# A change to a kernel

A Trainium2 kernel in raw Bass. Each change is traced through the code before it is run; then its result is given, and at the end why.

## The inputs

From the reference program:

~~~python
kernel_name = 'mk_adj_ffn_d1_adj_r2_0c1cb7'
~~~

The reference program's inputs, by name, type and shape:

~~~text
x: float32 [8192, 128]
adj: float32 [8192, 8192]
L0_gnn_W: float32 [128, 128]
L0_ffn_W_fx: float32 [512, 128]
L0_ffn_b_fx: float32 [512]
L0_ffn_W_x: float32 [512, 128]
L0_ffn_b_x: float32 [512]
L0_ffn_W_slice: float32 [64, 64]
L0_ffn_b_slice: float32 [64]
L0_ffn_temperature: float32 [1, 8, 1, 1]
L0_ffn_hy_in_w: float32 [1168, 512]
L0_ffn_hy_conv_w: float32 [640, 3]
L0_ffn_hy_conv_b: float32 [640]
L0_ffn_hy_dt_bias: float32 [8]
L0_ffn_hy_A_log: float32 [8]
L0_ffn_hy_D: float32 [8]
L0_ffn_hy_fcD_w: float32 [8, 512]
L0_ffn_hy_norm_w: float32 [512]
L0_ffn_hy_out_w: float32 [512, 512]
L0_ffn_out_w: float32 [128, 512]
L0_ffn_out_b: float32 [128]
~~~

## The kernel

This version passes the check below. Parts that the changes do not touch are left out, as marked.

~~~python
from collections import namedtuple
from contextlib import ExitStack, contextmanager
import concourse.bass as bass
from concourse import mybir
ALU = mybir.AluOpType
ACT = mybir.ActivationFunctionType
AX = mybir.AxisListType
F32 = mybir.dt.float32
F32R = mybir.dt.float32r
P = 128
D = 128
CH = 512
T4 = CH // P
RING = 4
H = 8
HD = 64
G = 64
HG = H * G
INNER = H * HD
NS = 64
CONV = INNER + 2 * NS
KW = 3
PROJ = 2 * INNER + 2 * NS + 2 * H
LN_EPS = 1e-5
EXP_MAX = 88.0
DECAY_MIN = -1.0e4
Chunk = namedtuple("Chunk", "n m J k last")
Seg = namedtuple("Seg", "rounds chunks")
class Steps:
    def __init__(self, sem, names):
        self.sem, self.names = sem, names.split()
    def value(self, name, rnd=0):
        return rnd * len(self.names) + self.names.index(name) + 1
def wait_step(eng, steps, name, rnd=0):
    eng.wait_ge(steps.sem, steps.value(name, rnd))
# ... lines 36 to 45 left out
def plan_first_reading(blocks):
    plan, n, m = [], 0, 0
    groups = blocks // RING
    for K in range(blocks):
# ... lines 50 to 58 left out
        segs, k = [], 0
        for part in parts:
            looped = len(parts) > 1 and part is parts[1]
            chunks = []
# ... lines 63 to 74 left out
def plan_second_reading(blocks, n, m):
    plan = []
    for I in reversed(range(blocks - 1)):
        a, b = divmod(I, RING)
        segs = []
        straight = RING - 1 - b
        if straight:
            segs.append(Seg(1, [Chunk(n + i, m + i, I + 1 + i, i, False) for i in range(straight)]))
# ... lines 83 to 88 left out
        for k in parts:
            if k:
                segs.append(Seg(k, [Chunk(n + i, m + i, RING * (a + 1 + done) + i, straight + RING * done + i if k == 1 else None, False)
                                    for i in range(RING)]))
                n, m, done = n + RING * k, m + RING * k, done + k
        plan.append((I, segs))
    return plan, n, m
def gnn_slice_ffn(nc, x, adj, gnn_W, W_fx, b_fx, W_x, b_x, W_slice, b_slice, temperature, in_w, conv_w,
                  conv_b, dt_bias, A_log, Dp, fcD_w, norm_w, hy_out_w, out_w, out_b, out):
    N = x.shape[0]
    BL = N // CH
    TILES = N // P
    first_plan, n1, m1 = plan_first_reading(BL)
    second_plan, n2, m2 = plan_second_reading(BL, n1, m1)
    contracted_at = {}
    for segs in first_plan:
        for seg in segs:
            for r in range(seg.rounds):
# ... lines 107 to 112 stand in the diff
    SLICE_ALONE = TILES - 6
    LATE = SLICE_ALONE - 3
    M0 = m1
    N0 = n1
    def sliced(m_base):
        i = m_base - M0
        k = i // 2
        return k if i > 0 and i % 2 == 1 and k < SLICE_ALONE else None
    with ExitStack() as ctx:
        def sb(name, shape, dt=F32):
            return ctx.enter_context(nc.sbuf_tensor(name, shape, dt))
        def psum(name, shape):
            return ctx.enter_context(nc.psum_tensor(name, shape, F32))
        def sem(name):
            return ctx.enter_context(nc.semaphore(name))
        turned = [psum(f"turned{i}", [P, 2 * CH]) for i in range(2)]
        acc = psum("acc", [P, CH])
        bank_a = psum("bank_a", [P, CH])
        bank_b = psum("bank_b", [P, CH])
        bank_c = psum("bank_c", [P, CH])
# ... lines 133 to 135 left out
        sup = sb("sup", [P, TILES, D])
# ... lines 137 to 143 left out
        lnx = sb("lnx", [P, T4, D])
        lnxT = sb("lnxT", [P, CH])
        logit = sb("logit", [P, 2, HG])
        expd = sb("expd", [P, 2, HG])
        sw = sb("sw", [P, 2, HG])
        w_raw = sw
        in_wT = sb("in_wT", [P, INNER // P, PROJ])
        hy_outT = sb("hy_outT", [P, INNER // P, INNER])
        W_fxT = sb("W_fxT", [P, INNER])
        out_wT = sb("out_wT", [P, INNER // P, D])
        fcD_T = sb("fcD_T", [P, INNER // P, H])
        gnn_WT = sb("gnn_WT", [P, D])
        W_logT = sb("W_logT", [P, HG])
        b_log = sb("b_log", [P, HG])
        ident = sb("ident", [P, P])
        ones = sb("ones", [P, 1])
        row_st = lnxT
        nat = lnx
# ... lines 162 to 166 left out
        mv = sb("mv", [P, T4, 2])
        sd = sb("sd", [P, T4])
        rstd4 = sb("rstd4", [P, T4])
# ... lines 170 to 175 stand in the diff
        mx = sb("mx", [P, H])
        neg_mx = sb("neg_mx", [P, 2, H])
        den = sb("den", [P, 2, H])
        rden = sb("rden", [P, 2, H])
        sw_sum = sb("sw_sum", [P, HG])
        temp = sb("temp", [P, H])
        rtemp = sb("rtemp", [P, H])
        bsl = sb("bsl", [P, G])
        out_bc = sb("out_bc", [P, 1])
        sw_dram = nc.dram_tensor("sw_dram", [N, HG], F32, kind="Internal").ap()
# ... lines 186 to 194 left out
        row_done = sem("row_done")
# ... lines 196 to 198 left out
        logits_in = sem("logits_in")
# ... lines 200 to 203 left out
        prep_v = Steps(sem("prep_v"), "stats aggr eps rstd norm")
        prep_a = Steps(sem("prep_a"), "sqrt")
        prep_t = Steps(sem("prep_t"), "support")
        deg_v = Steps(sem("deg_v"), "rows one inv scaled")
        deg_a = Steps(sem("deg_a"), "sqrt")
        fin_v = Steps(sem("fin_v"), "add relu x1 stats aggr eps")
        fin_t = Steps(sem("fin_t"), "turned")
# ... lines 211 to 216 left out
        sm_done = Steps(sem("sm_done"), "bias max neg")
# ... lines 218 to 220 left out
        sw_done = Steps(sem("sw_done"), "weights total")
# ... lines 222 to 224 left out
        set_v = Steps(sem("set_v"), "tmax tinv bx_wide wslT wlog blog_sum blog")
        set_t = Steps(sem("set_t"), "wslT wlog blog")
        units = [("in", in_w[r * P:min((r + 1) * P, PROJ), :], min(P, PROJ - r * P),
                  in_wT[:, :, r * P:min((r + 1) * P, PROJ)]) for r in range(-(-PROJ // P))]
        units += [("ho", hy_out_w[r * P:(r + 1) * P, :], P, hy_outT[:, :, r * P:(r + 1) * P])
                  for r in range(INNER // P)]
# ... lines 231 to 237 left out
        for K in range(BL):
            if K + 1 < BL:
                c_uses.append(("x", K + 1))
# ... lines 241 to 248 stand in the diff
        supf = sup[:, :, :].rearrange("p t d -> p (t d)")
        regions = [[ap, 0, size] for ap, size in (
            (supf, TILES * D), (logit[:, :, :].rearrange("p a g -> p (a g)"), 2 * HG),
            (expd[:, :, :].rearrange("p a g -> p (a g)"), 2 * HG))]
        def tmp(parts, *shape):
# ... lines 254 to 256 left out
            region = next(r for r in regions if r[1] + size <= r[2])
# ... lines 258 to 262 left out
        L = G
        KC = INNER // P
        TTs = tmp(P, HG)
        snorm = tmp(L, H)
        snorm_e = tmp(L, H)
        rsnorm = tmp(L, H)
        b_fx_w = sb("b_fx_w", [L, INNER])
        norm_ww = sb("norm_ww", [L, INNER])
        st_b = tmp(L, H, HD)
        st_s = st_b
        u_tok = tmp(L, INNER)
        uT = tmp(P, KC, L)
        z_tok = tmp(L, INNER)
        z_e = tmp(L, INNER)
        z_1 = z_e
        gate = tmp(L, INNER)
        CK = KC + 2
        cpad = tmp(P, CK, L + 2)
        cva = tmp(P, CK, L)
        cvb = tmp(P, CK, L)
        cvc = tmp(P, CK, L)
        cve = tmp(P, CK, L)
        xT = tmp(P, CK, L)
        conv_ws = sb("conv_ws", [P, CK, KW])
        conv_bs = sb("conv_bs", [P, CK])
        Cpad = tmp(NS, L + 2)
        x_tok = tmp(L, INNER)
        dtr = tmp(L, 2, H)
        dta = tmp(L, 2, H)
        dtb = tmp(L, 2, H)
        dtc = tmp(L, 2, H)
        dtd = tmp(L, 2, H)
        dtm = tmp(L, 2, H)
        dt = tmp(L, 2, H)
        dec = tmp(L, 2, H)
        decm = tmp(L, 2, H)
        dt_bw = sb("dt_bw", [L, H])
        a_lw = sb("a_lw", [L, H])
        a_cl = tmp(L, H)
        a_ex = tmp(L, H)
        Dw = sb("Dw", [L, H])
        seg_rhs = [tmp(L, H, L) for _ in range(2)]
        dec_e = [tmp(L, H, L) for _ in range(2)]
        cb = [tmp(L, L) for _ in range(2)]
        cbh = [tmp(L, H, L) for _ in range(2)]
        dmix = dec_e
        dsum = dec_e[0]
        fcd = tmp(L, H)
        xf = u_tok.rearrange("p (h c) -> p h c", h=H)
        y_s = z_tok
        yg = ygn = ygw = y_s
        ygs = sb("ygs", [L, 1])
        ygm = sb("ygm", [L, 1])
        ygq = sb("ygq", [L, 1])
        ygr = sb("ygr", [L, 1])
        ygT = tmp(P, KC, L)
# ... lines 319 to 331 stand in the diff
        y_out = [sem(f"y_out{i}") for i in range(2)]
        o_col = logit
        y_row = expd
# ... lines 335 to 341 left out
        fin_m = [m1] + [segs[-1].chunks[-1].m + RING * (segs[-1].rounds - 1) + 1 for _, segs in second_plan]
        fin_xt = [sum(1 for m in range(m1, fm + 1) if sliced(m) is not None) for fm in fin_m]
# ... lines 344 to 346 left out
        tiny = [
            (temp[:, :], wide(temperature.rearrange("a h b c -> (a h b c)"), P)),
            (b_xT[:, :], b_x.rearrange("(h c) -> c h", c=HD)),
            (bsl[:, :], wide(b_slice, P)),
# ... lines 351 to 353 left out
            (dt_bw[:, :], wide(dt_bias, L)),
            (a_lw[:, :], wide(A_log, L)),
            (Dw[:, :], wide(Dp, L)),
            (conv_ws[:, 0:KC, :], conv_w[0:INNER, :].rearrange("(k p) w -> p k w", p=P)),
            (conv_ws[0:NS, KC:CK, :], conv_w[INNER:CONV, :].rearrange("(k p) w -> p k w", p=NS)),
            (conv_bs[:, 0:KC], conv_b[0:INNER].rearrange("(k p) -> p k", p=P)),
            (conv_bs[0:NS, KC:CK], conv_b[INNER:CONV].rearrange("(k p) -> p k", p=NS)),
        ]
        TINY_FIRST = 3
# ... lines 363 to 365 left out
        def _(sp):
# ... lines 367 to 381 left out
            sp.dma_start(lnx[:, 1, :], gnn_W).then_inc(setup_in, 16)
            sp.dma_start(w_sl, W_slice).then_inc(setup_in, 16)
            sp.dma_start(w_x_c, W_x.rearrange("(h c) d -> c h d", c=HD)).then_inc(setup_in, 16)
            load_x(0)
            with nc.allow_non_contiguous_dma(reason="512 biases, turned"):
                for dst, src in tiny[:TINY_FIRST]:
                    sp.dma_start(dst, src).then_inc(logits_in, 16)
# ... lines 389 to 435 left out
        def _(pe):
            def turn(n, m, h, g=0):
# ... lines 438 to 441 left out
                for s in range(2):
                    for t in range(T4):
                        at = s * CH + t * P
                        col = (2 * h + s) * P
                        ins = pe.transpose(turned[h][:, at:at + P], a_ring[:, n % RING, t, col:col + P], ident[:, :])
                ins.then_inc(t_done, 1)
            def contract(m, h, first, last, g=0, stat_hi=None, stat_lo=None, into=acc):
                pe.wait_ge(lo_done, lin(2 * m + h + 1, 2 * RING, g))
                slot = 2 * (m % 2) + h
                sh = s_hi[:, m % 2] if stat_hi is None else stat_hi
                sl = s_lo[:, m % 2] if stat_lo is None else stat_lo
# ... lines 453 to 463 left out
            def chunk_sums(c, last, n_next, g=0):
                for h in range(2):
                    if n_next is not None:
# ... lines 467 to 474 stand in the diff
                    pe.wait_ge(c_copied, use)
                for t in range(T4):
                    ins = pe.transpose(bank_c[0:cols, t * P:t * P + k], src(t), ident[0:k, 0:k])
                ins.then_inc(c_filled, 1)
            def turn_x(K):
                wait_step(pe, prep_v, "norm", K)
                weights_turned(c_use(("x", K)), lambda t: lnx[:, t, :], P, P)
            def support(K):
# ... lines 483 to 485 left out
                bank = (bank_a, bank_b)[K % 2]
                for t in range(T4):
                    ins = pe.matmul(bank[:, t * D:(t + 1) * D], lnxT[:, t * P:(t + 1) * P], gnn_WT[:, :],
                                    start=True, stop=True)
                ins.then_inc(prep_t.sem, 1)
# ... lines 491 to 505 stand in the diff
                    k = units[u][2]
                    pe.wait_ge(w_landed[u % 2], 16 * (u // 2 + 1))
                    weights_turned(c_use(("w", u)), lambda t: w_raw[0:k, u % 2, t * P:(t + 1) * P], k, P)
            turn_x(0)
# ... lines 510 to 516 stand in the diff
                    with rounds(pe, seg.rounds) as g:
# ... lines 518 to 525 stand in the diff
                            if c.k == 1 and K < BL - 1:
                                support(K + 1)
                            if c.k in (1, 2):
                                turn_weights(K, c.k - 1)
            def finish(f):
# ... lines 531 to 533 left out
                else:
                    wait_step(pe, fin_v, "add", f - 1)
                    if fin_xt[f]:
                        pe.wait_ge(xtc_done, fin_xt[f])
                for t in range(T4):
                    ins = pe.transpose(bank_a[:, t * D:(t + 1) * D], row_st[:, t * P:(t + 1) * P], ident[:, :])
                ins.then_inc(fin_t.sem, 1)
            def slice_step(k, fins, g=0):
                R2 = RING // 2
                if 0 <= k < TILES:
                    pe.wait_ge(xa_done, lin(k + 1, R2, g))
                    wait_step(pe, fin_v, "add", fins - 1)
                    if k >= 1:
                        pe.wait_ge(xtc_done, lin(k, R2, g))
                    pe.transpose(bank_a[:, 0:P], xn_a[:, k % 2, :], ident[:, :]).then_inc(xt_done, 1)
                q = k - 1
                if 0 <= q < TILES:
# ... lines 551 to 553 left out
                    pe.matmul(bank_c[:, :], xnT[:, q % 2, :], W_logT[:, :], start=True, stop=True).then_inc(lg_done, 1)
                q = k - 5
                if 0 <= q < TILES:
                    pe.wait_ge(sw_done.sem, lin(sw_done.value("weights", q), 2 * R2, g))
                    pe.wait_ge(xb_done, lin(q + 1, R2, g))
                    pe.matmul(bank_b[:, :], xn_b[:, q % 2, :], sw[:, q % 2, :], start=(q == 0), stop=(q == TILES - 1),
# ... lines 560 to 567 stand in the diff
                            last = i == len(segs) - 1 and j == len(seg.chunks) - 1
                            chunk_sums(c, last, None if last and I == 0 else c.n + 1, g)
                            k = sliced(c.m)
                            if k is not None:
                                slice_step(k, fins, g)
                            if c.k == 0:
                                finish(fins)
                                fins += 1
            slice_step(SLICE_ALONE, fins)
            finish(fins)
            fins += 1
            for k in range(SLICE_ALONE + 1, SLICE_LAST + 1):
                slice_step(k, fins)
            def inc(ins):
                ins.then_inc(MIX_T.sem, 1)
            pe.wait_ge(tt_done, TILES)
            wait_step(pe, sw_done, "total", TILES - 1)
            for h in range(H):
                ins = pe.matmul(bank_a[0:G, h:h + 1], sw_sum[:, h * G:(h + 1) * G], ones[:, 0:1], start=True, stop=True)
            inc(ins)
            wait_step(pe, MIX_A, "TT")
            for h in range(H):
                ins = pe.matmul(bank_c[0:G, h * HD:(h + 1) * HD], TTs[:, h * G:(h + 1) * G],
                                W_fxT[:, h * HD:(h + 1) * HD], start=True, stop=True)
            inc(ins)
            wait_step(pe, MIX_V, "u")
            for c in range(KC):
# ... lines 595 to 600 stand in the diff
                                    uT[:, c, :], start=(c == 0), stop=(c == KC - 1))
            inc(ins)
            for k in range(2):
                for c in range(KC):
                    w0 = 2 * INNER + k * NS
# ... lines 606 to 629 stand in the diff
            inc(ins)
# ... lines 631 to 636 stand in the diff
                                start=True, stop=True)
            inc(ins)
            wait_step(pe, MIX_V, "ygw")
            for c in range(KC):
                ins = pe.transpose(bank_b[:, c * L:(c + 1) * L], ygw[:, c * P:(c + 1) * P], ident[0:L, 0:L])
            inc(ins)
            wait_step(pe, MIX_V, "ygTc")
            for k in range(KC):
                for c in range(KC):
                    ins = pe.matmul(bank_a[:, k * L:(k + 1) * L], hy_outT[:, c, k * P:(k + 1) * P], ygT[:, c, :],
                                    start=(c == 0), stop=(c == KC - 1))
            inc(ins)
            wait_step(pe, MIX_V, "bd1")
            for k in range(KC):
                ins = pe.matmul(bank_c[:, k * D:(k + 1) * D], bd[:, k, :], out_wT[:, k, :], start=True, stop=True)
            inc(ins)
            def back(r, g=0):
# ... lines 654 to 656 left out
                for t in range(T4):
                    ins = pe.transpose(bank_a[:, t * D:(t + 1) * D], o_col[:, r % 2, t * P:(t + 1) * P], ident[:, :])
# ... lines 659 to 668 left out
            wait_step(pe, MIX_V, "mlo")
# ... lines 670 to 678 left out
        def _(act):
            def high(m, h, g=0):
# ... lines 681 to 683 left out
                act.activation(hi[:, 2 * (m % 2) + h, :], turned[h][:, :], ACT.Copy).then_inc(hi_done, 1)
# ... lines 685 to 712 left out
            def save_sums(K):
                act.wait_ge(mm_done, 2 * (first_plan[K][-1].chunks[-1].m + 1))
                act.activation(rows[:, BL - 1 - K, :], acc[:, :], ACT.Copy).then_inc(row_done, 1)
# ... lines 716 to 746 left out
            def slice_step(k, g=0):
                R2 = RING // 2
                if 0 <= k < TILES:
# ... lines 750 to 752 left out
                    act.activation(xnT[:, k % 2, :], bank_a[:, 0:P], ACT.Copy).then_inc(xtc_done, 1)
                q = k - 2
                if 0 <= q < TILES:
# ... lines 756 to 758 left out
                    for h in range(H):
                        ins = act.activation(expd[:, q % 2, h * G:(h + 1) * G], logit[:, q % 2, h * G:(h + 1) * G],
                                             ACT.Exp, bias=neg_mx[:, q % 2, h:h + 1], accum_out=den[:, q % 2, h:h + 1])
                    ins.then_inc(exp_done, 1)
            for I, segs in second_plan:
                for seg in segs:
                    with rounds(act, seg.rounds) as g:
                        for c in seg.chunks:
# ... lines 767 to 769 left out
                            if c.m == M0:
                                save_sums(BL - 1)
                            k = sliced(c.m - 1)
                            if k is not None:
# ... lines 774 to 776 left out
            def inc(ins):
                ins.then_inc(MIX_A.sem, 1)
            act.wait_ge(tt_done, TILES)
# ... lines 780 to 798 stand in the diff
            inc(act.activation(ygq[:, :], ygm[:, :], ACT.Sqrt))
            wait_step(act, MIX_T, "M")
            inc(act.activation(m_hi[:, :], bank_c[:, :], ACT.Copy))
            def finish_columns(r, g=0):
# ... lines 803 to 805 left out
                act.activation(o_col[:, r % 2, :], (acc, bank_c)[r % 2][:, :], ACT.Identity, bias=out_bc[:, 0:1])\
# ... lines 807 to 820 left out
        def _(dve):
            def rest(m, h, g=0):
                dve.wait_ge(hi_done, lin(2 * m + h + 1, 2 * RING, g))
                slot = 2 * (m % 2) + h
                dve.tensor_tensor(lo[:, slot, :], turned[h][:, :], hi[:, slot, :], ALU.subtract).then_inc(lo_done, 1)
            def row_sums(c, g=0):
                dve.wait_ge(a_in[c.n % RING], lin(16 * (c.n // RING + 1), 16, g))
                dve.tensor_reduce(part[:, 2:T4, bass.ds(lin(c.J, RING, g), 1)],
                                  a_ring[:, c.n % RING, 2:T4, :], AX.X, ALU.add).then_inc(dve_sum, 1)
            def prepare(K):
# ... lines 831 to 839 left out
                dve.tensor_scalar(mv[:, :, 1], mv[:, :, 1], LN_EPS, None, ALU.add).then_inc(prep_v.sem, 1)
                wait_step(dve, prep_a, "sqrt", K)
                dve.reciprocal(rstd4[:, :], sd[:, :]).then_inc(prep_v.sem, 1)
                wait_step(dve, prep_v, "rstd", K)
                if K >= 1:
# ... lines 845 to 851 stand in the diff
                ins.then_inc(prep_v.sem, 1)
            def degrees(K):
                dve.wait_ge(act_sum, BL * (K + 1))
                dve.wait_ge(dve_sum, BL * (K + 1))
                dve.tensor_reduce(rsum[:, :], part[:, :, :], AX.X, ALU.add).then_inc(deg_v.sem, 1)
                wait_step(dve, deg_v, "rows", K)
                dve.tensor_scalar(rsum[:, :], rsum[:, :], 1.0, None, ALU.add).then_inc(deg_v.sem, 1)
                wait_step(dve, deg_a, "sqrt", K)
                dve.reciprocal(dcol[:, K * T4:(K + 1) * T4], rsq[:, :]).then_inc(deg_v.sem, 1)
                wait_step(dve, deg_v, "inv", K)
                wait_step(dve, prep_t, "support", K)
                bank = (bank_a, bank_b)[K % 2]
# ... lines 864 to 887 stand in the diff
                    prepare(K + 1)
                for seg in segs:
                    with rounds(dve, seg.rounds) as g:
                        for c in seg.chunks:
                            row_sums(c, g)
                            if c.last:
                                degrees(K)
# ... lines 895 to 900 stand in the diff
                    dve.tensor_copy(row_st[:, :], rows[:, f, :]).then_inc(fin_sums, 1)
                else:
                    dve.wait_ge(mm_done, 2 * fin_m[f])
                    dve.tensor_tensor(row_st[:, :], acc[:, :], rows[:, f, :], ALU.add).then_inc(fin_sums, 1)
            def finish_rows(f):
                I = BL - 1 - f
                wait_step(dve, fin_t, "turned", f)
                dve.tensor_tensor(nat[:, :, :], bank_a[:, :].rearrange("p (t d) -> p t d", t=T4),
                                  sup[:, I * T4:(I + 1) * T4, :], ALU.add).then_inc(fin_v.sem, 1)
                wait_step(dve, fin_v, "add", f)
                dve.scalar_tensor_tensor(out=nat[:, :, :], in0=nat[:, :, :], scalar=0.0,
                                         in1=dcol[:, I * T4:(I + 1) * T4].unsqueeze(2).to_broadcast([P, T4, D]),
                                         op0=ALU.max, op1=ALU.mult).then_inc(fin_v.sem, 1)
# ... lines 914 to 916 left out
                dve.tensor_tensor(x1[:, f * T4:(f + 1) * T4, :], nat[:, :, :], x_in[:, i % 2], ALU.add)\
                    .then_inc(fin_v.sem, 1)
            def finish_stats(f):
# ... lines 920 to 928 left out
                dve.tensor_scalar(mvx[:, f * T4:(f + 1) * T4, 1], mvx[:, f * T4:(f + 1) * T4, 1], LN_EPS, None, ALU.add)\
                    .then_inc(fin_v.sem, 1)
            def slice_logits(k, g=0):
                R2 = RING // 2
                q = k - 1
                if 0 <= q < TILES:
# ... lines 935 to 938 left out
                    dve.tensor_tensor(logit[:, q % 2, :], bank_c[:, :], b_log[:, :], ALU.add).then_inc(sm_done.sem, 1)
# ... lines 940 to 944 left out
                    dve.tensor_scalar(neg_mx[:, q % 2, :], mx[:, :], -1.0, None, ALU.mult).then_inc(sm_done.sem, 1)
            def slice_rows(k, g=0, count=1):
                R2 = RING // 2
                q = k + 1
                if 0 <= q < TILES:
# ... lines 950 to 953 left out
                    dve.tensor_scalar(xn_a[:, q % 2, :], x1[:, bass.ds(ti, 1), :].rearrange("p a d -> p (a d)"),
                                      mvx[:, bass.ds(ti, 1), 0], rstd[:, bass.ds(ti, 1)],
                                      ALU.subtract, ALU.mult).then_inc(xa_done, 1)
                q = k - 3
                if 0 <= q < TILES:
# ... lines 959 to 962 left out
                    dve.reciprocal(rden[:, q % 2, :], den[:, q % 2, :]).then_inc(rd_done, 1)
                    if q >= 2:
                        dve.wait_ge(tt_done, lin(q - 1, R2, g))
                    dve.tensor_scalar(xn_b[:, q % 2, :], x1[:, bass.ds(ti, 1), :].rearrange("p a d -> p (a d)"),
                                      mvx[:, bass.ds(ti, 1), 0], rstd[:, bass.ds(ti, 1)],
                                      ALU.subtract, ALU.mult).then_inc(xb_done, 1)
# ... lines 969 to 996 left out
            def V(name):
                wait_step(dve, MIX_V, name)
            def Aw(name):
                wait_step(dve, MIX_A, name)
            def Tw(name):
                wait_step(dve, MIX_T, name)
            order = iter(MIX_V.names)
            def inc(name, ins):
                assert next(order) == name, name
                ins.then_inc(MIX_V.sem, 1)
            def bc(ap, shape):
                return ap.unsqueeze(2).to_broadcast(shape)
            inc("gpad", dve.memset(cpad, 0.0))
            inc("C0", dve.memset(Cpad, 0.0))
            inc("C1", dve.memset(ygs[:, :], 0.0))
            dve.wait_ge(tiny_in, TINY)
            Tw("snorm")
            dve.tensor_scalar(a_cl, a_lw[:, :], EXP_MAX, None, ALU.min)
            inc("snorm", dve.tensor_copy(snorm, bank_a[0:L, 0:H]))
            V("snorm")
            inc("snorm_e", dve.tensor_scalar(snorm_e, snorm, 1e-5, None, ALU.add))
            V("snorm_e")
            inc("rsnorm", dve.reciprocal(rsnorm, snorm_e))
            inc("st_b", dve.tensor_tensor(st_b, b_fx_w[:, :].rearrange("p (h c) -> p h c", h=H),
                                          bc(snorm, [L, H, HD]), ALU.mult))
            V("st_b")
            Tw("st")
            inc("st_s", dve.tensor_tensor(st_s, bank_c[0:L, :].rearrange("p (h c) -> p h c", h=H), st_b, ALU.add))
            V("st_s")
# ... lines 1026 to 1031 stand in the diff
            inc("bpad", dve.tensor_copy(cpad[0:NS, KC:, 2:], acc[0:NS, 0:2 * L].rearrange("p (k l) -> p k l", k=2)))
            V("bpad")
            inc("c0", dve.tensor_tensor(cva, cpad[:, :, 0:L], bc(conv_ws[:, :, 0], [P, CK, L]), ALU.mult))
            inc("c1", dve.tensor_tensor(cvb, cpad[:, :, 1:L + 1], bc(conv_ws[:, :, 1], [P, CK, L]), ALU.mult))
            inc("c2", dve.tensor_tensor(cvc, cpad[:, :, 2:L + 2], bc(conv_ws[:, :, 2], [P, CK, L]), ALU.mult))
            V("c2")
            inc("c01", dve.tensor_tensor(cva, cva, cvb, ALU.add))
            V("c01")
# ... lines 1040 to 1052 stand in the diff
            inc("cr", dve.reciprocal(cve, cve))
            V("cr")
# ... lines 1055 to 1074 stand in the diff
            Tw("xtok")
            inc("xtok", dve.tensor_copy(x_tok, bank_b[0:L, :]))
            V("cb1")
            for i in range(2):
                inc(f"cbd{i}", dve.tensor_tensor(cbh[i], cb[i].unsqueeze(1).to_broadcast([L, H, L]),
                                                 bc(dt[:, i, :], [L, H, L]), ALU.mult))
            V("cbd1")
            for i in range(2):
                Aw(f"dec{i}")
# ... lines 1084 to 1099 stand in the diff
            inc("yg", dve.tensor_tensor(yg, y_s, gate, ALU.mult))
            V("yg")
            inc("ssq", dve.tensor_tensor_reduce(z_e, yg, yg, 1.0, 0.0, ALU.mult, ALU.add, ygs[:, :]))
            V("ssq")
            inc("mean", dve.tensor_scalar(ygm[:, :], ygs[:, :], 1.0 / INNER, 1e-5, ALU.mult, ALU.add))
            Aw("sqrt")
            inc("rms", dve.reciprocal(ygr[:, :], ygq[:, :]))
            V("rms")
            inc("ygn", dve.tensor_scalar(ygn, yg, ygr[:, 0:1], None, ALU.mult))
            V("ygn")
            inc("ygw", dve.tensor_tensor(ygw, ygn, norm_ww[:, :], ALU.mult))
            Tw("ygT")
            inc("ygTc", dve.tensor_copy(ygT, bank_b[:, 0:KC * L].rearrange("p (k l) -> p k l", k=KC)))
            rest(m2, 0)
            rest(m2, 1)
            Tw("ot")
            wait_step(dve, MIX_P, "bdz")
            src = bank_a[:, 0:KC * L].rearrange("p (k l) -> p k l", k=KC)
            inc("bd0", dve.tensor_copy(bd[0:HD, :, 0:G], src[0:HD]))
            inc("bd1", dve.tensor_copy(bd[HD:P, :, G:2 * G], src[HD:P]))
            Aw("mhi")
            inc("mlo", dve.tensor_tensor(m_lo[:, :], bank_c[:, :], m_hi[:, :], ALU.subtract))
            def rows_out(r, g=0):
# ... lines 1123 to 1125 left out
                dve.tensor_tensor(y_row[:, r % 2, :].rearrange("p (t d) -> p t d", t=T4),
                                  bank_a[:, :].rearrange("p (t d) -> p t d", t=T4),
                                  x1[:, bass.ds(lin(r * T4, RING * T4, g), T4), :], ALU.add).then_inc(y_done, 1)
# ... lines 1129 to 1139 left out
            rows_out(BL - 2)
            rows_out(BL - 1)
        @block.gpsimd
# ... lines 1143 to 1148 stand in the diff
            pool.memset(more[:, :], 1.0)
            pool.memset(conv_ws[:, :, :], 0.0)
            pool.memset(conv_bs[:, :], 0.0).then_inc(ident_ok, 1)
            pool.wait_ge(ident_ok, 3)
            pool.affine_select(out=less[:, :], in_=less[:, :], compare_op=ALU.is_gt, fill=0.0, base=0,
                               pattern=[[1, L]], channel_multiplier=-1)
            pool.affine_select(out=more[:, :], in_=more[:, :], compare_op=ALU.is_gt, fill=0.0, base=0,
                               pattern=[[-1, L]], channel_multiplier=1)
            pool.affine_select(out=ident[:, :], in_=ident[:, :], compare_op=ALU.not_equal, fill=1.0, base=0,
                               pattern=[[-1, P]], channel_multiplier=1).then_inc(ident_ok, 1)
            with nc.allow_non_contiguous_dma(reason="a few hundred parameters"):
                for dst, src in tiny[TINY_FIRST:]:
# ... lines 1161 to 1165 left out
            def slice_step(k, g=0):
                R2 = RING // 2
                q = k - 3
                if 0 <= q < TILES:
# ... lines 1170 to 1177 left out
                    pool.tensor_tensor(s3, expd[:, q % 2, :].rearrange("p (h g) -> p h g", h=H),
                                       rden[:, q % 2, :].unsqueeze(2).to_broadcast([P, H, G]), ALU.mult)\
# ... lines 1180 to 1186 left out
                    pool.tensor_tensor(sw_sum[:, :], sw_sum[:, :], sw[:, q % 2, :], ALU.add).then_inc(sw_done.sem, 1)
            def roots(f):
                wait_step(pool, fin_v, "eps", f)
                pool.tensor_tensor(rstd[:, f * T4:(f + 1) * T4], mvx[:, f * T4:(f + 1) * T4, 1],
                                   half[:, :].to_broadcast([P, T4]), ALU.pow).then_inc(rstd_done, 1)
            for segs in first_plan:
                for seg in segs:
                    if any(c.m is not None for c in seg.chunks):
                        with rounds(pool, seg.rounds) as g:
                            for c in seg.chunks:
                                if c.m is not None:
                                    support_rest(c, g)
            for f, (I, segs) in enumerate(second_plan):
                for seg in segs:
# ... lines 1201 to 1216 stand in the diff
                    .then_inc(y_out[r % 2], 16)
            with rounds(pool, BL // RING) as g:
                for r in range(RING):
# ... lines 1220 to 1241 left out
~~~

## The check

Each version is built for the chip and then run in the instruction-level simulator with its race detector on. The run must end, and the outputs must be finite and agree with the reference within bounds. A version can fail by a data race, a semaphore race, a deadlock, NaN or inf, wrong values, a read of memory that it has not written, or a refusal by the build. The simulator fills memory that was never written with NaN and refuses most reads of bytes that still belong to an earlier tile.

## Change 1, to the kernel above

~~~diff
--- before.py
+++ after.py
@@ -107,6 +107,7 @@
                 contracted_at.update((c.n + RING * r, c.m + RING * r) for c in seg.chunks if c.m is not None)
     n_at = {m: n for n, m in contracted_at.items()}
     n_at[m1] = n1
+    first_blocks = [next(c.m for seg in segs for c in seg.chunks if c.k == 0) for segs in first_plan]
     second_blocks = [segs[0].chunks[0].m for _, segs in second_plan]
     assert n1 == BL * BL and n1 % RING == 0 and n2 % RING == 0 and m2 % 2 == 0
     SLICE_LAST = TILES + 4
@@ -170,6 +171,7 @@
         mvx = sb("mvx", [P, TILES, 2])
         rstd = sb("rstd", [P, TILES])
         half = sb("half", [P, 1])
+        minus_one = sb("minus_one", [P, 1])
         xns = sb("xns", [P, 6, D])
         xn_a, xn_b, xnT = xns[:, 0:2, :], xns[:, 2:4, :], xns[:, 4:6, :]
         junk = xns[:, 0:4, :].rearrange("p a d -> p (a d)").bitcast(mybir.dt.bfloat16)
@@ -241,8 +243,8 @@
             c_uses += [("w", u) for u in unit_block if unit_block[u] == K]
         def c_use(u):
             return c_uses.index(u)
-        w_sl = lnx[0:G, 0, 0:HD]
-        w_slT = lnx[0:HD, 2, 0:G]
+        w_sl = xns[0:G, 4, 0:HD]
+        w_slT = xns[0:HD, 5, 0:G]
         w_x_c = expd[0:HD, :, :].rearrange("c a (h d) -> c (a h) d", d=D)
         b_xT = sb("b_xT", [HD, H])
         b_x_wide = logit[0:HD, :, :].rearrange("c a (h d) -> c (a h) d", d=P)
@@ -319,13 +321,13 @@
         bd = lnxT[:, :].rearrange("p (k d) -> p k d", k=KC)
         less = sb("less", [L, L])
         more = sb("more", [L, L])
-        MIX_V = Steps(sem("mix_v"), "gpad C0 C1 snorm snorm_e rsnorm st_b st_s u uTc xpad bpad c0 c1 c2 c01 c012 cb "
-                      "dt_add dt_neg dt_abs ce1 cr xT Cp dt_one dt_max dt dtm decm "
-                      "rhs0 rhs1 cb0 cb1 xtok cbd0 cbd1 mix0 mix1 dsum zc zr gate fcd xf y yg ssq mean rms "
+        MIX_V = Steps(sem("mix_v"), "gpad C0 C1 snorm snorm_e rsnorm st_b st_s u uTc dt_add dt_neg dt_abs dt_one dt_max dt dtm decm "
+                      "rhs0 rhs1 xpad bpad c0 c1 c2 c01 c012 cb ce1 cr xT Cp "
+                      "cb0 cb1 xtok cbd0 cbd1 mix0 mix1 dsum fcd xf y yg ssq mean rms "
                       "ygn ygw ygTc bd0 bd1 mlo")
-        MIX_A = Steps(sem("mix_a"), "TT aexp cexp dexp dln u_z zexp dec0 dec1 sqrt mhi")
-        MIX_T = Steps(sem("mix_t"), "snorm st uT xbc bc dt z cb xtok seg0 seg1 fcd y ygT ot M")
-        MIX_P = Steps(sem("mix_p"), "bdz")
+        MIX_A = Steps(sem("mix_a"), "TT aexp dexp dln dec0 dec1 cexp u_z zexp sqrt mhi")
+        MIX_T = Steps(sem("mix_t"), "snorm st uT dt xbc bc seg0 seg1 z cb xtok fcd y ygT ot M")
+        MIX_P = Steps(sem("mix_p"), "bdz plus power gate")
         ot_done = sem("ot_done")
         nat_done = sem("nat_done")
         y_done = sem("y_done")
@@ -467,8 +469,12 @@
                         turn(n_next, c.m + 1, h, g)
                     if h == 0:
                         pe.wait_ge(sl_done, lin(c.m + 1, RING, g))
-                        if c.k == 0 and c.m >= M0:
+                        if c.k == 0 and c.m in first_blocks[1:]:
+                            pe.wait_ge(row_done, first_blocks.index(c.m))
+                        if c.k == 0 and c.m in second_blocks:
                             pe.wait_ge(fin_sums, second_blocks.index(c.m) + 1)
+                        if c.m == M0:
+                            pe.wait_ge(row_done, BL)
                     contract(c.m, h, c.k == 0, last, g)
             def weights_turned(use, src, k, cols):
                 if use >= 1:
@@ -491,15 +497,6 @@
             pe.wait_ge(ident_ok, 4)
             pe.wait_ge(setup_in, 48)
             pe.transpose(bank_c[:, 0:P], lnx[:, 1, :], ident[:, :]).then_inc(c_filled, 1)
-            pe.transpose(bank_a[0:HD, 0:G], w_sl, ident[0:G, 0:G]).then_inc(set_t.sem, 1)
-            wait_step(pe, set_v, "wslT")
-            for h in range(H):
-                ins = pe.matmul(bank_a[:, h * G:(h + 1) * G], w_x_c[:, h, :], w_slT, start=True, stop=True)
-            ins.then_inc(set_t.sem, 1)
-            for h in range(H):
-                ins = pe.matmul(bank_b[:, h * G:(h + 1) * G], b_x_wide[:, h, :], w_slT, start=True, stop=True)
-            ins.then_inc(set_t.sem, 1)
-            wait_step(pe, set_v, "blog")
             def turn_weights(K, i):
                 u = PER * (K - FIRST_UNITS) + i
                 if 0 <= u and u in unit_block and unit_block[u] == K:
@@ -510,7 +507,16 @@
             support(0)
             turn_x(1)
             support(1)
-            for h in range(2):
+            pe.transpose(acc[0:HD, 0:G], w_sl, ident[0:G, 0:G]).then_inc(set_t.sem, 1)
+            wait_step(pe, set_v, "wslT")
+            for h in range(H):
+                ins = pe.matmul(turned[0][:, h * G:(h + 1) * G], w_x_c[:, h, :], w_slT, start=True, stop=True)
+            ins.then_inc(set_t.sem, 1)
+            for h in range(H):
+                ins = pe.matmul(turned[1][:, h * G:(h + 1) * G], b_x_wide[:, h, :], w_slT, start=True, stop=True)
+            ins.then_inc(set_t.sem, 1)
+            for h, name in enumerate(("wlog", "blog_sum")):
+                wait_step(pe, set_v, name)
                 turn(n_at[0], 0, h)
             for K, segs in enumerate(first_plan):
                 for seg in segs:
@@ -518,8 +524,6 @@
                         for c in seg.chunks:
                             if c.m is None:
                                 continue
-                            if c.k == 0 and K >= 1:
-                                pe.wait_ge(row_done, K)
                             chunk_sums(c, c.last, n_at[c.m + 1], g)
                             if c.k == 0 and 1 <= K < BL - 1:
                                 turn_x(K + 1)
@@ -560,8 +564,6 @@
                               skip_group_check=True).then_inc(tt_done, 1)
             fins = 0
             for I, segs in second_plan:
-                if fins == 0:
-                    pe.wait_ge(row_done, BL)
                 for i, seg in enumerate(segs):
                     with rounds(pe, seg.rounds) as g:
                         for j, c in enumerate(seg.chunks):
@@ -595,6 +597,10 @@
                 ins = pe.transpose(bank_b[:, c * L:(c + 1) * L], u_tok[:, c * P:(c + 1) * P], ident[0:L, 0:L])
             inc(ins)
             wait_step(pe, MIX_V, "uTc")
+            for c in range(KC):
+                ins = pe.matmul(bank_a[0:L, 0:2 * H], uT[:, c, :], in_wT[:, c, PROJ - 2 * H:PROJ],
+                                start=(c == 0), stop=(c == KC - 1))
+            inc(ins)
             for k in range(KC):
                 for c in range(KC):
                     ins = pe.matmul(bank_b[:, k * L:(k + 1) * L], in_wT[:, c, INNER + k * P:INNER + (k + 1) * P],
@@ -606,24 +612,20 @@
                     ins = pe.matmul(acc[0:NS, k * L:(k + 1) * L], in_wT[:, c, w0:w0 + NS],
                                     uT[:, c, :], start=(c == 0), stop=(c == KC - 1))
             inc(ins)
-            for c in range(KC):
-                ins = pe.matmul(bank_a[0:L, 0:2 * H], uT[:, c, :], in_wT[:, c, PROJ - 2 * H:PROJ],
-                                start=(c == 0), stop=(c == KC - 1))
-            inc(ins)
-            for c in range(KC):
-                ins = pe.matmul(bank_c[0:L, :], uT[:, c, :], in_wT[:, c, 0:INNER], start=(c == 0), stop=(c == KC - 1))
-            inc(ins)
-            wait_step(pe, MIX_V, "Cp")
-            for i, at in ((0, 0), (1, 2)):
-                ins = pe.matmul(acc[0:L, i * L:(i + 1) * L], xT[0:NS, KC, :], Cpad[:, at:at + L], start=True, stop=True)
-            inc(ins)
-            for c in range(KC):
-                ins = pe.transpose(bank_b[0:L, c * P:(c + 1) * P], xT[:, c, :], ident[:, :])
-            inc(ins)
             for i, (w, name) in enumerate(((more, "rhs0"), (less, "rhs1"))):
                 wait_step(pe, MIX_V, name)
                 inc(pe.matmul(turned[i][0:L, 0:H * L], w[:, :], seg_rhs[i].rearrange("p a b -> p (a b)"),
                               start=True, stop=True))
+            for c in range(KC):
+                ins = pe.matmul(bank_c[0:L, :], uT[:, c, :], in_wT[:, c, 0:INNER], start=(c == 0), stop=(c == KC - 1))
+            inc(ins)
+            wait_step(pe, MIX_V, "Cp")
+            for i, at in ((0, 0), (1, 2)):
+                ins = pe.matmul(acc[0:L, i * L:(i + 1) * L], xT[0:NS, KC, :], Cpad[:, at:at + L], start=True, stop=True)
+            inc(ins)
+            for c in range(KC):
+                ins = pe.transpose(bank_b[0:L, c * P:(c + 1) * P], xT[:, c, :], ident[:, :])
+            inc(ins)
             wait_step(pe, MIX_V, "dt_add")
             for c in range(KC):
                 ins = pe.matmul(bank_a[0:L, 0:H], xT[:, c, :], fcD_T[:, c, :], start=(c == 0), stop=(c == KC - 1))
@@ -631,6 +633,7 @@
             wait_step(pe, MIX_A, "dec1")
             for h in range(2):
                 turn(n2, m2, h)
+            wait_step(pe, MIX_A, "u_z")
             wait_step(pe, MIX_V, "dsum")
             for h in range(H):
                 ins = pe.matmul(bank_c[0:L, h * HD:(h + 1) * HD], dsum[:, h, :], x_tok[:, h * HD:(h + 1) * HD],
@@ -780,19 +783,19 @@
             inc(act.activation(TTs, bank_b[:, :], ACT.Copy))
             wait_step(act, MIX_V, "snorm")
             inc(act.activation(a_ex, a_cl, ACT.Exp))
-            wait_step(act, MIX_V, "cb")
-            inc(act.activation(cve, cvb, ACT.Exp, scale=-1.0))
             wait_step(act, MIX_V, "dt_abs")
             inc(act.activation(dtc, dtb, ACT.Exp))
             wait_step(act, MIX_V, "dt_one")
             inc(act.activation(dtd, dtm, ACT.Ln))
+            for i in range(2):
+                wait_step(act, MIX_T, f"seg{i}")
+                inc(act.activation(dec_e[i], turned[i][0:L, 0:H * L].rearrange("p (h l) -> p h l", h=H), ACT.Exp))
+            wait_step(act, MIX_V, "cb")
+            inc(act.activation(cve, cvb, ACT.Exp, scale=-1.0))
             wait_step(act, MIX_T, "z")
             inc(act.activation(z_tok, bank_c[0:L, :], ACT.Copy))
             wait_step(act, MIX_A, "u_z")
             inc(act.activation(z_e, z_tok, ACT.Exp, scale=-1.0))
-            for i in range(2):
-                wait_step(act, MIX_T, f"seg{i}")
-                inc(act.activation(dec_e[i], turned[i][0:L, 0:H * L].rearrange("p (h l) -> p h l", h=H), ACT.Exp))
             for h in range(2):
                 high(m2, h)
             wait_step(act, MIX_V, "mean")
@@ -845,7 +848,6 @@
                     dve.wait_ge(c_filled, c_use(("x", K - 1)) + 1)
                 else:
                     dve.wait_ge(c_filled, 1)
-                    wait_step(dve, set_t, "wslT")
                 for t in range(T4):
                     ins = dve.tensor_scalar(lnx[:, t, :], x_in[:, K % 2, t, :], mv[:, t, 0:1], rstd4[:, t:t + 1],
                                             ALU.subtract, ALU.mult)
@@ -864,24 +866,25 @@
                 dve.tensor_tensor(sup[:, K * T4:(K + 1) * T4, :], bank[:, :].rearrange("p (t d) -> p t d", t=T4),
                                   dcol[:, K * T4:(K + 1) * T4].unsqueeze(2).to_broadcast([P, T4, D]),
                                   ALU.mult).then_inc(deg_v.sem, 1)
-            dve.wait_ge(logits_in, 16 * TINY_FIRST)
-            dve.tensor_scalar(temp[:, :], temp[:, :], 1e-6, None, ALU.max).then_inc(set_v.sem, 1)
-            wait_step(dve, set_v, "tmax")
-            dve.reciprocal(rtemp[:, :], temp[:, :]).then_inc(set_v.sem, 1)
-            dve.tensor_copy(b_x_wide, b_xT[:, :].unsqueeze(2).to_broadcast([HD, H, P])).then_inc(set_v.sem, 1)
-            wait_step(dve, set_t, "wslT")
-            dve.tensor_copy(w_slT, bank_a[0:HD, 0:G]).then_inc(set_v.sem, 1)
-            rt = rtemp[:, :].unsqueeze(2).to_broadcast([P, H, G])
-            wait_step(dve, set_t, "wlog")
-            wait_step(dve, set_v, "tinv")
-            dve.tensor_tensor(W_logT[:, :].rearrange("p (h g) -> p h g", h=H),
-                              bank_a[:, :].rearrange("p (h g) -> p h g", h=H), rt, ALU.mult).then_inc(set_v.sem, 1)
-            wait_step(dve, set_t, "blog")
-            bl = b_log[:, :].rearrange("p (h g) -> p h g", h=H)
-            dve.tensor_tensor(bl, bank_b[:, :].rearrange("p (h g) -> p h g", h=H),
-                              bsl[:, :].unsqueeze(1).to_broadcast([P, H, G]), ALU.add).then_inc(set_v.sem, 1)
-            wait_step(dve, set_v, "blog_sum")
-            dve.tensor_tensor(bl, bl, rt, ALU.mult).then_inc(set_v.sem, 1)
+            def logits_setup():
+                dve.wait_ge(logits_in, 16 * TINY_FIRST)
+                dve.tensor_scalar(temp[:, :], temp[:, :], 1e-6, None, ALU.max).then_inc(set_v.sem, 1)
+                wait_step(dve, set_v, "tmax")
+                dve.reciprocal(rtemp[:, :], temp[:, :]).then_inc(set_v.sem, 1)
+                dve.tensor_copy(b_x_wide, b_xT[:, :].unsqueeze(2).to_broadcast([HD, H, P])).then_inc(set_v.sem, 1)
+                wait_step(dve, set_t, "wslT")
+                dve.tensor_copy(w_slT, acc[0:HD, 0:G]).then_inc(set_v.sem, 1)
+                rt = rtemp[:, :].unsqueeze(2).to_broadcast([P, H, G])
+                wait_step(dve, set_t, "wlog")
+                wait_step(dve, set_v, "tinv")
+                dve.tensor_tensor(W_logT[:, :].rearrange("p (h g) -> p h g", h=H),
+                                  turned[0][:, 0:HG].rearrange("p (h g) -> p h g", h=H), rt, ALU.mult).then_inc(set_v.sem, 1)
+                wait_step(dve, set_t, "blog")
+                bl = b_log[:, :].rearrange("p (h g) -> p h g", h=H)
+                dve.tensor_tensor(bl, turned[1][:, 0:HG].rearrange("p (h g) -> p h g", h=H),
+                                  bsl[:, :].unsqueeze(1).to_broadcast([P, H, G]), ALU.add).then_inc(set_v.sem, 1)
+                wait_step(dve, set_v, "blog_sum")
+                dve.tensor_tensor(bl, bl, rt, ALU.mult).then_inc(set_v.sem, 1)
             prepare(0)
             for K, segs in enumerate(first_plan):
                 if K + 1 < BL:
@@ -895,6 +898,8 @@
                             if c.m is not None:
                                 rest(c.m, 0, g)
                                 rest(c.m, 1, g)
+                    if K == 0 and seg is segs[0]:
+                        logits_setup()
             def finish_sums(f):
                 if f == 0:
                     dve.wait_ge(row_done, BL)
@@ -1026,6 +1031,27 @@
             inc("u", dve.tensor_tensor(u_tok.rearrange("p (h c) -> p h c", h=H), st_s, bc(rsnorm, [L, H, HD]), ALU.mult))
             Tw("uT")
             inc("uTc", dve.tensor_copy(uT, bank_b[:, 0:KC * L].rearrange("p (k l) -> p k l", k=KC)))
+            Tw("dt")
+            inc("dt_add", dve.tensor_tensor(dtr, bank_a[0:L, 0:2 * H].rearrange("p (a h) -> p a h", a=2),
+                                            dt_bw[:, :].unsqueeze(1).to_broadcast([L, 2, H]), ALU.add))
+            V("dt_add")
+            inc("dt_neg", dve.tensor_scalar(dta, dtr, -1.0, None, ALU.mult))
+            V("dt_neg")
+            inc("dt_abs", dve.tensor_tensor(dtb, dtr, dta, ALU.min))
+            Aw("dexp")
+            inc("dt_one", dve.tensor_scalar(dtm, dtc, 1.0, None, ALU.add))
+            inc("dt_max", dve.tensor_scalar(dtr, dtr, 0.0, None, ALU.max))
+            Aw("dln")
+            V("dt_max")
+            inc("dt", dve.tensor_tensor(dt, dtr, dtd, ALU.add))
+            V("dt")
+            inc("dtm", dve.tensor_tensor(dec, dt, a_ex.unsqueeze(1).to_broadcast([L, 2, H]), ALU.mult))
+            V("dtm")
+            inc("decm", dve.tensor_scalar(decm, dec, -1.0, DECAY_MIN, ALU.mult, ALU.max))
+            V("decm")
+            for i, w in enumerate((less, more)):
+                inc(f"rhs{i}", dve.tensor_tensor(seg_rhs[i], w[:, :].unsqueeze(1).to_broadcast([L, H, L]),
+                                                 bc(decm[:, i, :], [L, H, L]), ALU.mult))
             Tw("xbc")
             inc("xpad", dve.tensor_copy(cpad[:, 0:KC, 2:], bank_b[:, 0:KC * L].rearrange("p (k l) -> p k l", k=KC)))
             Tw("bc")
@@ -1040,13 +1066,6 @@
             inc("c012", dve.tensor_tensor(cva, cva, cvc, ALU.add))
             V("c012")
             inc("cb", dve.tensor_tensor(cvb, cva, bc(conv_bs[:, :], [P, CK, L]), ALU.add))
-            Tw("dt")
-            inc("dt_add", dve.tensor_tensor(dtr, bank_a[0:L, 0:2 * H].rearrange("p (a h) -> p a h", a=2),
-                                            dt_bw[:, :].unsqueeze(1).to_broadcast([L, 2, H]), ALU.add))
-            V("dt_add")
-            inc("dt_neg", dve.tensor_scalar(dta, dtr, -1.0, None, ALU.mult))
-            V("dt_neg")
-            inc("dt_abs", dve.tensor_tensor(dtb, dtr, dta, ALU.min))
             Aw("cexp")
             inc("ce1", dve.tensor_scalar(cve, cve, 1.0, None, ALU.add))
             V("ce1")
@@ -1055,20 +1074,6 @@
             inc("xT", dve.tensor_tensor(xT, cvb, cve, ALU.mult))
             V("xT")
             inc("Cp", dve.tensor_copy(Cpad[:, 1:L + 1], xT[0:NS, KC + 1, :]))
-            Aw("dexp")
-            inc("dt_one", dve.tensor_scalar(dtm, dtc, 1.0, None, ALU.add))
-            inc("dt_max", dve.tensor_scalar(dtr, dtr, 0.0, None, ALU.max))
-            Aw("dln")
-            V("dt_max")
-            inc("dt", dve.tensor_tensor(dt, dtr, dtd, ALU.add))
-            V("dt")
-            inc("dtm", dve.tensor_tensor(dec, dt, a_ex.unsqueeze(1).to_broadcast([L, 2, H]), ALU.mult))
-            V("dtm")
-            inc("decm", dve.tensor_scalar(decm, dec, -1.0, DECAY_MIN, ALU.mult, ALU.max))
-            V("decm")
-            for i, w in enumerate((less, more)):
-                inc(f"rhs{i}", dve.tensor_tensor(seg_rhs[i], w[:, :].unsqueeze(1).to_broadcast([L, H, L]),
-                                                 bc(decm[:, i, :], [L, H, L]), ALU.mult))
             Tw("cb")
             inc("cb0", dve.tensor_tensor(cb[0], acc[0:L, 0:L], less[:, :], ALU.mult))
             inc("cb1", dve.tensor_tensor(cb[1], acc[0:L, L:2 * L], more[:, :], ALU.mult))
@@ -1084,16 +1089,12 @@
                 inc(f"mix{i}", dve.tensor_tensor(dmix[i], dec_e[i], cbh[i], ALU.mult))
             V("mix1")
             inc("dsum", dve.tensor_tensor(dsum, dmix[0], dmix[1], ALU.add))
-            inc("zc", dve.tensor_scalar(z_1, z_e, 1.0, None, ALU.add))
-            V("zc")
-            inc("zr", dve.reciprocal(z_1, z_1))
-            V("zr")
-            inc("gate", dve.tensor_tensor(gate, z_tok, z_1, ALU.mult))
             Tw("fcd")
             inc("fcd", dve.tensor_tensor(fcd, bank_a[0:L, 0:H], Dw[:, :], ALU.add))
             V("fcd")
             inc("xf", dve.tensor_tensor(xf, x_tok.rearrange("p (h c) -> p h c", h=H), bc(fcd, [L, H, HD]), ALU.mult))
             V("xf")
+            wait_step(dve, MIX_P, "gate")
             Tw("y")
             inc("y", dve.tensor_tensor(y_s, bank_c[0:L, :], xf.rearrange("p h c -> p (h c)"), ALU.add))
             V("y")
@@ -1143,6 +1144,7 @@
         def _(pool):
             pool.memset(ident[:, :], 0.0).then_inc(ident_ok, 1)
             pool.memset(ones[:, :], 1.0)
+            pool.memset(minus_one[:, :], -1.0)
             pool.memset(half[:, :], -0.5).then_inc(ident_ok, 1)
             pool.memset(sw_sum[:, :], 0.0)
             pool.memset(less[:, :], 1.0)
@@ -1201,16 +1203,22 @@
                     with rounds(pool, seg.rounds) as g:
                         for c in seg.chunks:
                             support_rest(c, g)
-                            if c.k == min(f, 2):
-                                roots(f)
                             k = sliced(c.m - 3)
                             if k is not None:
                                 slice_step(k, g)
+                            if c.k == min(f, 2):
+                                roots(f)
             slice_step(SLICE_ALONE)
             roots(BL - 1)
             for k in range(SLICE_ALONE + 1, SLICE_LAST + 1):
                 slice_step(k)
             pool.memset(bd, 0.0).then_inc(MIX_P.sem, 1)
+            wait_step(pool, MIX_A, "zexp")
+            pool.tensor_tensor(z_1, z_e, ones[0:L, :].to_broadcast([L, INNER]), ALU.add).then_inc(MIX_P.sem, 1)
+            wait_step(pool, MIX_P, "plus")
+            pool.tensor_tensor(z_1, z_1, minus_one[0:L, :].to_broadcast([L, INNER]), ALU.pow).then_inc(MIX_P.sem, 1)
+            wait_step(pool, MIX_P, "power")
+            pool.tensor_tensor(gate, z_tok, z_1, ALU.mult).then_inc(MIX_P.sem, 1)
             def store_y(r, g=0):
                 pool.wait_ge(y_done, lin(r + 1, RING, g))
                 pool.dma_start(out_rows[g * -RING + (BL - 1 - r)], y_row[:, r % 2, :].rearrange("p (t d) -> p t d", t=T4))\
~~~

### Trace

1. Hunks in order.
 - `first_blocks`: m of each first-plan block's `k == 0` chunk.
 - New `minus_one` [P,1].
 - `w_sl`, `w_slT` move from `lnx` to `xns` slots 4 and 5.
 - `MIX_V`, `MIX_A`, `MIX_T` reordered; `MIX_P` grows to four names.
 - `chunk_sums`: the `row_done` waits move in, after `turn`.
 - PE logits setup moves after `support(1)`, into `acc`, `turned[0]`, `turned[1]`.
 - PE loops lose two `row_done` waits.
 - PE mix: dt goes first into `bank_a`, seg moves before z, and a `u_z` wait is added before y.
 - ACT: dec moves before cexp.
 - DVE: `prepare` loses a `wslT` wait, `logits_setup()` runs after K=0's first segment, the dt chain moves up, and the gate goes to Pool.
 - Pool: `minus_one` memset, `roots` after `slice_step`, three gate operations.

2. `first_blocks` and the waits. The old wait was `row_done >= K` at `c.k == 0`, K >= 1. The new one is `first_blocks.index(c.m)`, which is 1 for K=1 and BL-1 for the last, so the values agree. It sits before `contract(c.m, 0, True, ...)`, the first write of `acc`, so `acc` stays guarded. `turn` before it writes only `turned`.

3. Can PE now wait for an ACT save that itself needs a later turn? At m=M0 PE has issued `turn(M0+1, 0)`, then waits for `fin_sums >= 1` and `row_done >= BL`. ACT issues `save_sums(BL - 1)` at its own `c.m == M0`, after left-out lines 767-769. Its separate `high(m2, h)` after the loop, with `n_next` None for the final chunk, indicates that the loop takes `high(c.m)`. Chunk M0 was turned in the preceding chunk, through `n_at[m1] = n1`. The save needs `mm_done >= 2*m1`, all issued already. The wait is reachable.

4. `w_sl` in `xns`. `junk` covers slots 0:4; slots 4 and 5 are `xnT`, written by ACT only in `slice_step`. DMA writes slot 4 and PE waits `setup_in >= 48` before the transpose. DVE writes slot 5 and PE waits `set_v` "wslT" before reading. The old need for `wslT` before `prepare(0)` wrote `lnx` goes with the move; `gnn_W` in `lnx[:, 1]` keeps `c_filled >= 1`.

5. PSUM of the setup. The transpose goes to `acc`. Eight 64-column matmuls fill 512 fp32 columns, one bank, of each `turned`. PE waits "wlog" before `turn(..., 0)` and "blog_sum" before `turn(..., 1)`: the DVE reads of each bank are finished. `acc` was read at "wslT", before any `contract`. `b_x_wide` is "bx_wide", lower than "wslT" on the same counter. Support uses `bank_a`, `bank_b`, now untouched earlier.

6. Removed wait on "blog". PE reads `W_logT` in `slice_step`; that is "wlog", still waited. `b_log` is written and read by DVE only, with many later DVE-on-DVE semaphore waits between. The Trainium skill says the Vector queue is strict FIFO and that a same-engine read after write needs a semaphore; a wait on a later increment supplies it.

7. Does `logits_setup` come too late on DVE? PE needs "norm" of block 1 for `turn_x(1)`; DVE runs `prepare(0)` and then `prepare(1)` at K=0, before the segment. Then DVE finishes `segs[0]` and waits for PE. If `segs[0]` held the m=0 chunk, `rest(0, 0)` would wait on a turn that waits on "wlog": a cycle. `degrees(0)` runs at `c.last` and needs `dve_sum >= BL`, so contraction in block 0 follows all row sums. The slice schedule gives a lower bound: `sliced` must reach TILES-7 within BL(BL-1)/2 chunks, hence BL at least 16, which N // CH = 8192 // 512 = 16 meets, and the plan has a looped `parts[1]` when there are several parts. A first part holding all sixteen chunks is improbable, but the deciding lines 50-58 and 63-74 are left out. ACT's copy of block 1's transpose is likewise in left-out lines.

8. MIX order. DVE: uTc, dt_add to rhs1, xpad to Cp, cb0 onward equals the names, with an assert on each. ACT issues TT, aexp, dexp, dln, dec0, dec1, cexp, u_z, zexp, sqrt, mhi: equal. PE issues snorm, st, uT, dt, xbc, bc, seg0, seg1, z, cb, xtok, fcd: equal.

9. Cycle search there. rhs1 needs dln; dln needs dt_one; dt_one needs dexp; dexp needs dt_abs: only dt from PE. seg1 needs rhs1, dec1 needs seg1, cexp needs dec1 and "cb", and Cp needs cexp. PE cb waits for Cp after z. No edge returns.

10. Banks in the mix. dt overwrites `bank_a` after "uTc", past the snorm copy. fcd overwrites it after "dt_add". cb overwrites `acc` after Cp, past bpad; xtok overwrites `bank_b`, past xpad. y overwrites `bank_c`, read by ACT at u_z. dec1 now precedes u_z, so dec1 alone would no longer cover it; the added `wait_step(pe, MIX_A, "u_z")` does. `turn(n2, m2, h)` follows dec1, the last read of `turned`.

11. Gate on Pool. `z_e` and `z_tok` are done at "zexp". `ones` and `minus_one` are memset before the `ident_ok` wait for 3. All operands are SBUF at partitions 0:64, equal shapes, and each core stays in its own partitions. `ALU.pow` already runs on Pool in `roots`. The value (1+e)^-1 equals the reciprocal. "plus" and "power" are waited in turn. DVE waits for "gate" before "y" overwrites `z_tok`, and "ssq" rewrites `z_e` still later. "bdz" keeps value 1.

12. `roots` after `slice_step`. With BL=16, plan f starts at index f(f+1)/2. Both meet only when index-3 is odd. f=0: neither slice. f=4: index 12, k=4, DVE `slice_rows(4)` wants tile 5, block 1. f=12: index 80, k=38, tile 39, block 9, below 12. f=13 (93) and f=14 (107) have no slice. No slice waits for the root behind it.

13. Forecast: the printed orders and waits hold. The riskiest new access is y's write to `bank_c` against ACT's z copy, closed by the `u_z` wait. The residual doubt is a deadlock around `logits_setup` if the left-out plan or ACT order differs from the reading in step 7. A pass is expected.

Verdict before the run: it passes the check (chance of passing: 82 in 100).

### Result

The version passed the check.

## Why change 1 passed

A near version failed with a data race:

~~~text
RaceCondition: Single-core race (core 0)
WRITE(sup) without proper synchronization with prior op READ(sup) which is Activation instruction #1947, but this WRITE is only synchronized with Activation instructions through #1946.
Prior Instruction I-16256 : ACT Activation wait:S[mix_a]>=8 out=[dt.float32@sup_set+2328:[[8192, 64], [1, 512]]] in=[dt.float32@sup_set+1816:[[8192, 64], [1, 512]], 0, -1, 0] func=ActivationFunctionType.Exp  update:S[mix_a]++1
[cut]
~~~

From that version to this one:

~~~diff
--- before.py
+++ after.py
@@ -1095,8 +1095,8 @@
             inc("xf", dve.tensor_tensor(xf, x_tok.rearrange("p (h c) -> p h c", h=H), bc(fcd, [L, H, HD]), ALU.mult))
             V("xf")
+            wait_step(dve, MIX_P, "gate")
             Tw("y")
             inc("y", dve.tensor_tensor(y_s, bank_c[0:L, :], xf.rearrange("p h c -> p (h c)"), ALU.add))
             V("y")
-            wait_step(dve, MIX_P, "gate")
             inc("yg", dve.tensor_tensor(yg, y_s, gate, ALU.mult))
             V("yg")
~~~

The place most easily broken is `y_s = z_tok`: DVE's "y" overwrites the buffer that ACT's `act.activation(z_e, z_tok, ACT.Exp, scale=-1.0)` and Pool's `pool.tensor_tensor(gate, z_tok, z_1, ALU.mult)` read. Before the change, DVE's `Aw("dec1")` covered the exponential, because ACT then issued "zexp" before "dec0"; the gate product was DVE's own. Change 1 moves "dec0" and "dec1" ahead and the product to Pool, so that cover is gone.

PE's new `wait_step(pe, MIX_A, "u_z")` lets `Tw("y")` imply only "u_z", value 8 of `MIX_A`; "zexp" is 9. In the near version `wait_step(dve, MIX_P, "gate")` came after "y". Its message names the prior read: an Exp waiting `S[mix_a]>=8`, input at `sup_set+1816`, output at +2328. Summing the `tmp` sizes (512+24+512+512+256) gives `z_tok` at 1816, and `z_e` at 2328, so #1947 is "zexp" and #1946 likely "u_z". The message cuts off before naming the writer, but the repair moves the wait past one writing instruction only, DVE's "y", which writes `y_s`, the same bytes as `z_tok`.

With the wait before "y", gate completes after Pool waited for "zexp", so both readers are finished. The rule, that an overwrite must be ordered after earlier reads on other engines, comes from the message; the skill's overview also calls unsynchronised access a hazard.

On a chip. No chip run of this version is shown, and a pass in the simulator leaves that open.

The trace in hindsight. The forecast was right. Step 11 decided it: it saw that DVE waits for "gate" before "y" overwrites `z_tok`, the very line the near version had misplaced. Step 13 instead ranked "y's write to `bank_c`" as the riskiest access; the `u_z` wait does close that one, but does not cover the `z_tok` read by "zexp".

Steps 3 and 7 rested partly on left-out lines; step 7 called a first part holding all sixteen chunks "improbable", a guess, and step 12 took its BL of 16 from there. The pass settles the open doubt of step 7: `logits_setup` causes no deadlock in this run.

To carry over. When a change reorders one engine's steps and moves a consumer to another engine, check for every buffer reused under an alias that the overwriting instruction waits for the last reader, not merely for an earlier step of the same counter.
